# A change to a kernel

A Trainium2 kernel in Tile for eight cores. Each change is traced through the code before it is run; then its result is given, and at the end why.

## The inputs

From the reference program:

~~~python
kernel_name = 'mk_xattn_ffn_d1_seqx_r4_0c28ee'
~~~

The reference program's inputs, by name, type and shape, before any split over the cores:

~~~text
x: bfloat16 [8, 256, 256]
ctx_1024: bfloat16 [8, 256, 256]
L0_xattn_Wq: bfloat16 [256, 256]
L0_xattn_bq: bfloat16 [256]
L0_xattn_Wk: bfloat16 [256, 256]
L0_xattn_bk: bfloat16 [256]
L0_xattn_Wv: bfloat16 [256, 256]
L0_xattn_bv: bfloat16 [256]
L0_xattn_Wo: bfloat16 [256, 256]
L0_xattn_bo: bfloat16 [256]
L0_ffn_Wr: bfloat16 [8, 256]
L0_ffn_W1: bfloat16 [8, 1024, 256]
L0_ffn_b1: bfloat16 [8, 1024]
L0_ffn_W2: bfloat16 [8, 256, 1024]
L0_ffn_b2: bfloat16 [8, 256]
~~~

## The kernel

This version passes the check below.

~~~python
from concourse import mybir
from concourse.masks import make_identity
BF = mybir.dt.bfloat16
F32 = mybir.dt.float32
I32 = mybir.dt.int32
U32 = mybir.dt.uint32
A = mybir.AluOpType
AF = mybir.ActivationFunctionType
AX = mybir.AxisListType
E = mybir.EngineType
SAFE2 = 16.0 * 60.0 * 60.0
ALL = ("core_a", "core_b", "hbm")
def input_shard_spec():
    return {"x": (ALL, None, None), "ctx_1024": (ALL, None, None)}
def kernel(tc, ins, outs):
    nc = tc.nc
    out = outs[0]
    x = ins["x"][0]
    ctx = ins["ctx_1024"][0]
    Wq, Wk, Wv, Wo = (ins[f"L0_xattn_W{c}"][:, :] for c in "qkvo")
    bq, bv, bo = (ins[f"L0_xattn_b{c}"] for c in "qvo")
    Wr = ins["L0_ffn_Wr"][:, :]
    W1, b1 = ins["L0_ffn_W1"], ins["L0_ffn_b1"]
    W2, b2 = ins["L0_ffn_W2"], ins["L0_ffn_b2"]
    V, S, G, T = nc.vector, nc.scalar, nc.gpsimd, nc.tensor
    with (
        tc.sbuf_pool(name="const", bufs=1) as cp,
        tc.sbuf_pool(name="work", bufs=2) as wp,
        tc.psum_pool(name="ps", bufs=1) as pp,
        tc.manual_schedule(engines={E.PE, E.Activation, E.DVE, E.Pool}),
    ):
        BUFS = {"t": 4, "m": 1, "o": 1, "h": 1, "y": 1}
        def ps(tag, shape, dt, name):
            return pp.tile(shape, dt, name=name, tag=tag, bufs=BUFS[tag])
        ctxT = cp.tile([128, 2, 256], BF, name="ctxT")
        WvT = cp.tile([128, 2, 256], BF, name="WvT")
        WoT = cp.tile([128, 2, 256], BF, name="WoT")
        W1T = [cp.tile([128, 2, 1024], BF, name=f"W1T{e}") for e in range(8)]
        W2T = [cp.tile([128, 8, 256], BF, name=f"W2T{e}") for e in range(8)]
        xin = [cp.tile([128, 256], BF, name=f"xin{t}") for t in range(2)]
        Wqn = cp.tile([128, 2, 256], BF, name="Wqn")
        Wkn = cp.tile([128, 2, 256], BF, name="Wkn")
        Wrn = cp.tile([8, 256], BF, name="Wrn")
        b1n = cp.tile([64, 128], BF, name="b1n")
        b2n = cp.tile([8, 256], BF, name="b2n")
        bvB = cp.tile([128, 256], BF, name="bvB")
        boB = cp.tile([128, 256], BF, name="boB")
        bpad = cp.tile([1, 16, 32], BF, name="bpad")
        bcol = cp.tile([128, 4], F32, name="bcol")
        ident = cp.tile([128, 128], BF, name="ident")
        r2 = "(t p) c -> p t c"
        S.dma_start(xin[0][:], x[0:128, :])
        S.dma_start(Wkn[:], Wk.rearrange(r2, p=128))
        S.dma_start(Wqn[:], Wq.rearrange(r2, p=128))
        S.dma_start(bvB[:], bv[:].partition_broadcast(128))
        S.dma_start(boB[:], bo[:].partition_broadcast(128))
        nc.sync.dma_start_transpose(ctxT[:], ctx)
        nc.sync.dma_start_transpose(WvT[:], Wv)
        nc.sync.dma_start_transpose(WoT[:], Wo)
        for e in range(8):
            nc.sync.dma_start_transpose(W1T[e][:], W1[e])
            nc.sync.dma_start_transpose(W2T[e][:], W2[e])
        wz = cp.tile([128, 512], BF, name="wz")
        V.memset(wz[:], 0.0)
        make_identity(nc, ident[:])
        V.memset(bpad[:, :, 16:32], 0.0)
        G.dma_start(bpad[:, :, 0:16], bq[:].rearrange("(o h d) -> o h d", o=1, d=16))
        iota_i = cp.tile([128, 8], I32, name="iota_i")
        G.iota(iota_i[:], pattern=[[1, 8]], base=0, channel_multiplier=0)
        G.dma_start(xin[1][:], x[128:256, :])
        G.dma_start(Wrn[:], Wr)
        G.dma_start(b1n[:], b1[:, :].rearrange("e (t m) -> (e t) m", m=128))
        mhalf = cp.tile([128, 1], F32, name="mhalf")
        V.memset(mhalf[:], -0.5)
        ones = cp.tile([1, 256], BF, name="ones")
        V.memset(ones[:], 1.0)
        WkP = cp.tile([128, 2, 16, 32], BF, name="WkP")
        V.memset(WkP[:, :, :, 16:32], 0.0)
        WqP = cp.tile([128, 2, 16, 32], BF, name="WqP")
        V.memset(WqP[:, :, :, 16:32], 0.0)
        Vaug = cp.tile([128, 2, 16, 17], BF, name="Vaug")
        V.memset(Vaug[:, :, :, 16:17], 1.0)
        colones = cp.tile([128, 1], BF, name="colones")
        V.memset(colones[:], 1.0)
        blk = cp.tile([128, 4], BF, name="blk")
        V.memset(blk[:], 0.0)
        for j in range(4):
            V.memset(blk[32 * j : 32 * j + 32, j : j + 1], 1.0)
        identF = cp.tile([128, 128], F32, name="identF")
        V.tensor_copy(identF[:], ident[:])
        krow = cp.tile([128, 1], F32, name="krow")
        V.tensor_reduce(krow[:], identF[:].rearrange("p (a b) -> p a b", b=32)[:, :, 16], axis=AX.X, op=A.add)
        iota8 = cp.tile([128, 8], F32, name="iota8")
        V.tensor_copy(iota8[:], iota_i[:])
        dz = wp.tile([128, 1], F32, name="dz")
        S.copy(dz[:], mhalf[:])
        wu = ps("h", [128, 512], F32, "wu")
        def warm_pe(n):
            for _ in range(n):
                T.matmul(wu[:], wz[:, 0:128], wz[:], start=True, stop=True)
        warm_pe(7)
        bps = ps("m", [128, 4], F32, "bps")
        for g in range(4):
            T.matmul(bps[:, g : g + 1], bpad[:, 4 * g : 4 * g + 4, :].rearrange("o a b -> o (a b)"), ones[:, 0:1], start=True, stop=True)
        def pad_tr(nat, c, tag):
            p = ps(tag, [128, 2, 128], BF, "pw")
            for o in range(2):
                T.transpose(p[:, o, :], nat[:, o, c * 128 : c * 128 + 128], ident[:])
            return p
        def pad_copy(p, dst, c, eng):
            v = p[:].rearrange("p o (h d) -> p (o h) d", d=16)
            (eng.copy if eng is S else eng.tensor_copy)(dst[:, c, :, 0:16], v)
        def wslice(w, c, g):
            return w[:, c, 4 * g : 4 * g + 4, :].rearrange("p a b -> p (a b)")
        def q_mm(o, t, g):
            for c in range(2):
                T.matmul(o, wslice(WqP, c, g), xnT[t][:, c, :], start=(c == 0), stop=(c == 1))
        def ln_tiles(nm):
            return [wp.tile([128, n], F32, name=f"{p}{nm}") for p, n in (("st", 6), ("mv", 2), ("ve", 1), ("rs", 1))]
        def ln_finish(st, mv, ve, rs):
            V.tensor_scalar(ve[:], mv[:, 1:2], 1e-5, None, op0=A.add)
            G.tensor_tensor(rs[:], ve[:], mhalf[:], op=A.pow)
            return mv, rs
        def ln_stats(src, nm):
            st, mv, ve, rs = ln_tiles(nm)
            V.bn_stats(st[:], src[:])
            V.bn_aggr(mv[:], st[:])
            return ln_finish(st, mv, ve, rs)
        def ln_apply(dst, src, mv, rs):
            V.tensor_scalar(dst[:], src[:], mv[:, 0:1], rs[:, 0:1], op0=A.subtract, op1=A.mult)
        KT = cp.tile([128, 4, 256], BF, name="KT")
        xnT = [cp.tile([128, 2, 128], BF, name=f"xnT{t}") for t in range(2)]
        QT = cp.tile([128, 4, 2, 128], BF, name="QT")
        xn = [cp.tile([128, 256], BF, name=f"xn{t}") for t in range(2)]
        KS = cp.tile([128, 4, 256], BF, name="KS")
        QS = [cp.tile([128, 4, 128], BF, name=f"QS{t}") for t in range(2)]
        def k_mm(gp):
            kp = ps("to"[gp], [128, 2, 256], F32, "kp")
            for i in range(2):
                for c in range(2):
                    T.matmul(kp[:, i, :], wslice(WkP, c, 2 * gp + i), ctxT[:, c, :], start=(c == 0), stop=(c == 1))
            return kp
        def x_tr(t):
            xp = ps("t", [128, 2, 128], BF, "xp")
            for c in range(2):
                T.transpose(xp[:, c, :], xn[t][:, c * 128 : c * 128 + 128], ident[:])
            return xp
        a0 = ln_stats(xin[0], "a0")
        l1 = ln_tiles("a1")
        V.bn_stats(l1[0][:], xin[1][:])
        pk = [pad_tr(Wkn, c, "t") for c in range(2)]
        pq = [pad_tr(Wqn, c, "ty"[c]) for c in range(2)]
        pad_copy(pk[0], WkP, 0, V)
        pad_copy(pk[1], WkP, 1, S)
        V.bn_aggr(l1[1][:], l1[0][:])
        V.tensor_copy(bcol[:], bps[:])
        ln_apply(xn[0], xin[0], *a0)
        a1 = ln_finish(*l1)
        pad_copy(pq[0], WqP, 0, V)
        pad_copy(pq[1], WqP, 1, V)
        xp0 = x_tr(0)
        V.tensor_copy(xnT[0][:], xp0[:])
        k0 = k_mm(0)
        S.activation(KT[:, 0:2, :], k0[:], AF.Identity, bias=krow[:, 0:1])
        def q_half(t, gp, tags="ym"):
            qp = ps(tags[gp], [128, 2, 128], F32, f"qp{gp}")
            for i in range(2):
                q_mm(qp[:, i, :], t, 2 * gp + i)
            V.tensor_tensor(
                QT[:, 2 * gp : 2 * gp + 2, t, :], qp[:], bcol[:, 2 * gp : 2 * gp + 2].unsqueeze(2).to_broadcast([128, 2, 128]), op=A.add
            )
        q_half(0, 0)
        G.tensor_tensor(KS[:, 0:2, :], KT[:, 0:2, :], KT[:, 0:2, :], op=A.mult)
        k1 = k_mm(1)
        q_half(0, 1)
        G.tensor_tensor(QS[0][:], QT[:, :, 0, :], QT[:, :, 0, :], op=A.mult)
        V.tensor_scalar(KT[:, 2:4, :], k1[:], krow[:, 0:1], None, op0=A.add)
        ln_apply(xn[1], xin[1], *a1)
        G.tensor_tensor(KS[:, 2:4, :], KT[:, 2:4, :], KT[:, 2:4, :], op=A.mult)
        PT = cp.tile([128, 16, 2, 2, 128], BF, name="PT")
        Ops = [None, None]
        def sts(t, *ns):
            for n in ns:
                g0, j = 2 * (n // 4), n % 4
                tp = ps("t", [128, 2, 2, 128], F32, "tp")
                r = slice(32 * j, 32 * j + 32)
                for i in range(2):
                    for k in range(2):
                        T.matmul(tp[:, i, k, :], KT[r, g0 + i, k * 128 : k * 128 + 128], QT[r, g0 + i, t, :], start=True, stop=True)
                h0 = 8 * (n // 4) + j
                S.activation(PT[:, h0 : h0 + 5 : 4, :, t, :], tp[:], AF.Exp, scale=0.25)
        def pv(t, *ns, o=None):
            for n in ns:
                h0 = 8 * (n // 4) + n % 4
                for h in (h0, h0 + 4):
                    for k in range(2):
                        T.matmul((o or Ops[t])[:, h, 0:17], PT[:, h, k, t, :], Vaug[:, k, h, :], start=(k == 0), stop=(k == 1))
        def true_max_softmax():
            negI = wp.tile([128, 128], BF, name="negI")
            V.tensor_scalar(negI[:], ident[:], -1.0, None, op0=A.mult)
            stg = wp.tile([128, 2, 4, 128], BF, name="stg")
            V.memset(stg[:], 0.0)
            KD = cp.tile([128, 4, 4, 256], BF, name="KD")
            V.memset(KD[:], 0.0)
            for j in range(4):
                V.tensor_copy(KD[32 * j : 32 * j + 32, :, j, :], KT[32 * j : 32 * j + 32, :, :])
            for t in range(2):
                for g in range(4):
                    for j in (0, 2):
                        sp = ps("t", [128, 2, 256], F32, "sp")
                        T.matmul(sp[:].rearrange("p a b -> p (a b)"), QT[:, g, t, :], KD[:, g, j : j + 2, :].rearrange("p a b -> p (a b)"), start=True, stop=True)
                        V.tensor_reduce(stg[:, t, g, 32 * j + 16 : 32 * j + 49 : 32], sp[:], axis=AX.X, op=A.max)
            qm = wp.tile([128, 4, 2, 128], BF, name="qm")
            for gp in range(2):
                mT = ps("y", [128, 2, 2, 128], F32, "mT")
                for i in range(2):
                    for t in range(2):
                        T.matmul(mT[:, i, t, :], stg[:, t, 2 * gp + i, :], negI[:], start=True, stop=True)
                V.tensor_tensor(qm[:, 2 * gp : 2 * gp + 2, :, :], mT[:], QT[:, 2 * gp : 2 * gp + 2, :, :], op=A.add)
            for h in range(16):
                g, r = h // 4, slice(32 * (h % 4), 32 * (h % 4) + 32)
                tp = ps("t", [128, 2, 256], F32, "tpm")
                for k in range(2):
                    T.matmul(
                        tp[:, k, :], KT[r, g, k * 128 : k * 128 + 128], qm[r, g, :, :].rearrange("p a b -> p (a b)"), start=True, stop=True
                    )
                S.activation(PT[:, h, :, :, :].rearrange("p k t q -> p k (t q)"), tp[:], AF.Exp, scale=0.25)
        WrT = cp.tile([128, 2, 8], BF, name="WrT")
        b1T = cp.tile([128, 64], F32, name="b1T")
        sts(0, 0, 1)
        sts(0, 2, 3)
        vps = [ps("my"[k], [128, 256], F32, "vp") for k in range(2)]
        for k in range(2):
            for c in range(2):
                T.matmul(vps[k][:], ctxT[:, c, k * 128 : k * 128 + 128], WvT[:, c, :], start=(c == 0), stop=(c == 1))
        xp1 = ps("o", [128, 2, 128], BF, "xp1")
        for c in range(2):
            T.transpose(xp1[:, c, :], xn[1][:, c * 128 : c * 128 + 128], ident[:])
        V.tensor_copy(xnT[1][:], xp1[:])
        for k in range(2):
            V.tensor_tensor(
                Vaug[:, k, :, 0:16], vps[k][:].rearrange("p (h d) -> p h d", d=16), bvB[:].rearrange("p (h d) -> p h d", d=16), op=A.add
            )
        xb = [cp.tile([128, 256], F32, name=f"xb{t}") for t in range(2)]
        for t in range(2):
            G.tensor_tensor(xb[t][:], xin[t][:], boB[:], op=A.add)
        sts(0, 4, 5)
        q_half(1, 0, "my")
        q_half(1, 1, "my")
        Ops[0] = ps("o", [128, 16, 32], F32, "Ops0")
        pv(0, 0, 1)
        sts(0, 6, 7)
        wrp = ps("y", [128, 80], BF, "wrp")
        for c in range(2):
            T.transpose(wrp[:, 8 * c : 8 * c + 8], Wrn[:, c * 128 : c * 128 + 128], ident[0:8, 0:8])
        T.transpose(wrp[:, 16:80], b1n[:], ident[0:64, 0:64])
        V.tensor_copy(WrT[:].rearrange("p a b -> p (a b)"), wrp[:, 0:16])
        V.tensor_copy(b1T[:], wrp[:, 16:80])
        V.tensor_tensor(QS[1][:], QT[:, :, 1, :], QT[:, :, 1, :], op=A.mult)
        warm_pe(1)
        pv(0, 2, 3)
        sts(1, 0, 1)
        nrm = ps("m", [128, 4, 4, 4], F32, "nrm")
        for i, (src, w) in enumerate(((KS, 0), (KS, 1), (QS[0], 0), (QS[1], 0))):
            for g in range(4):
                T.matmul(nrm[:, i, g, :], src[:, g, w * 128 : w * 128 + 128], blk[:], start=True, stop=True)
        nm = wp.tile([128, 2], BF, name="nm")
        V.tensor_reduce(nm[:], nrm[:].rearrange("p (a b) g j -> p a (b g j)", a=2), axis=AX.X, op=A.max)
        pv(0, 4, 5)
        sts(1, 2, 3)
        warm_pe(1)
        pv(0, 6, 7)
        G.dma_start(b2n[:], b2[:, :])
        x1 = [cp.tile([128, 256], F32, name=f"x1{t}") for t in range(2)]
        x2 = [cp.tile([128, 256], F32, name=f"x2{t}") for t in range(2)]
        x2T = [cp.tile([128, 2, 128], BF, name=f"x2T{t}") for t in range(2)]
        x2L = [cp.tile([128, 2, 128], BF, name=f"x2L{t}") for t in range(2)]
        wgt = [cp.tile([128, 8], F32, name=f"wgt{t}") for t in range(2)]
        acc = [cp.tile([128, 256], F32, name=f"acc{t}") for t in range(2)]
        OT = [cp.tile([128, 2, 128], BF, name=f"OT{t}") for t in range(2)]
        On = [cp.tile([128, 256], BF, name=f"On{t}") for t in range(2)]
        lb = [ln_tiles(f"b{t}") for t in range(2)]
        def tail_norm(t, o):
            rec = wp.tile([128, 16], F32, name="rec")
            V.reciprocal(rec[:], o[:, :, 16])
            V.tensor_tensor(
                On[t][:].rearrange("p (h d) -> p h d", d=16),
                o[:, :, 0:16],
                rec[:].unsqueeze(2).to_broadcast([128, 16, 16]),
                op=A.mult,
            )
        def tail_tr(t):
            op_ = ps("m", [128, 2, 128], BF, "op_")
            for c in range(2):
                T.transpose(op_[:, c, :], On[t][:, c * 128 : c * 128 + 128], ident[:])
            V.tensor_copy(OT[t][:], op_[:])
        def tail_wo(t):
            xo = ps("m", [128, 256], F32, "xo")
            for c in range(2):
                T.matmul(xo[:], OT[t][:, c, :], WoT[:, c, :], start=(c == 0), stop=(c == 1))
            V.tensor_tensor(x1[t][:], xo[:], xb[t][:], op=A.add)
            st, mv, ve, rs = lb[t]
            V.bn_stats(st[:], x1[t][:])
            V.bn_aggr(mv[:], st[:])
            ln_finish(st, mv, ve, rs)
        box = {}
        def tail_x2(t):
            xp = ps("m", [128, 2, 128], F32, "xp2")
            for c in range(2):
                T.transpose(xp[:, c, :], x2[t][:, c * 128 : c * 128 + 128], identF[:])
            V.tensor_copy(x2T[t][:], xp[:])
            box["xp", t] = xp
        def tail_lo(t):
            V.tensor_tensor(x2L[t][:], box["xp", t][:], x2T[t][:], op=A.subtract)
        def route_a(t):
            lg = ps("m", [128, 8], F32, "lg")
            for i, src in enumerate((x2T[t], x2L[t])):
                for c in range(2):
                    T.matmul(lg[:], src[:, c, :], WrT[:, c, :], start=(i + c == 0), stop=(i + c == 2))
            sc = wp.tile([128, 8], F32, name="sc")
            m8 = wp.tile([128, 8], F32, name="m8")
            i8 = wp.tile([128, 8], U32, name="i8")
            V.tensor_copy(sc[:], lg[:])
            V.max(m8[:], sc[:])
            V.max_index(i8[:], m8[:], sc[:])
            d = wp.tile([128, 1], F32, name="d")
            V.tensor_tensor(d[:], m8[:, 1:2], m8[:, 0:1], op=A.subtract)
            fi = wp.tile([128, 2], F32, name="fi")
            V.tensor_copy(fi[:], i8[:, 0:2])
            return d, fi
        def route_b(t, d, fi):
            th = wp.tile([128, 1], F32, name="th")
            S.activation(th[:], d[:], AF.Tanh, scale=0.5)
            w12 = wp.tile([128, 2], F32, name="w12")
            V.tensor_scalar(w12[:, 0:1], th[:], -0.5, 0.5, op0=A.mult, op1=A.add)
            V.tensor_scalar(w12[:, 1:2], th[:], 0.5, 0.5, op0=A.mult, op1=A.add)
            oh = wp.tile([128, 2, 8], F32, name="oh")
            for k in range(2):
                V.tensor_scalar(oh[:, k, :], iota8[:], fi[:, k : k + 1], w12[:, k : k + 1], op0=A.is_equal, op1=A.mult)
            V.tensor_tensor(wgt[t][:], oh[:, 0, :], oh[:, 1, :], op=A.add)
            wgb = wp.tile([128, 8], BF, name=f"wgb{t}")
            V.tensor_copy(wgb[:], wgt[t][:])
            return wgb
        def route_c(t, wgb):
            wTp = ps("m", [8, 128], BF, "wTp")
            T.transpose(wTp[:], wgb[:], ident[:])
            wT = wp.tile([8, 128], BF, name="wT")
            V.tensor_copy(wT[:], wTp[:])
            return wT
        def route_d(t, wT):
            b2p = ps("m", [128, 256], F32, "b2p")
            T.matmul(b2p[:], wT[:], b2n[:], start=True, stop=True)
            V.tensor_tensor(acc[t][:], b2p[:], x1[t][:], op=A.add)
        nt = ps("y", [1, 2, 128], F32, "nt")
        for i in range(2):
            T.matmul(nt[:, i, :], nm[:, i : i + 1], ident[:], start=True, stop=True)
        n2 = wp.tile([1, 2], F32, name="n2")
        V.tensor_reduce(n2[:], nt[:], axis=AX.X, op=A.max)
        bnd = wp.tile([1, 1], F32, name="bnd")
        G.tensor_tensor(bnd[:], n2[:, 0:1], n2[:, 1:2], op=A.mult)
        flag = wp.tile([1, 1], I32, name="flag")
        G.tensor_scalar(flag[:], bnd[:], SAFE2, None, op0=A.is_gt)
        tail_norm(0, Ops[0])
        sts(1, 4, 5)
        warm_pe(1)
        tail_tr(0)
        sts(1, 6, 7)
        tail_wo(0)
        ln_apply(x2[0], x1[0], lb[0][1], lb[0][3])
        unsafe = nc.values_load(
            flag[0:1, 0:1], engines=[E.PE, E.DVE, E.Activation, E.Pool], skip_runtime_bounds_check_because="a comparison writes 0 or 1"
        )
        with tc.If(unsafe != 0, preferred_fallthrough_block=True):
            true_max_softmax()
            o0 = ps("m", [128, 16, 32], F32, "Ofb")
            pv(0, *range(8), o=o0)
            tail_norm(0, o0)
            tail_tr(0)
            tail_wo(0)
            ln_apply(x2[0], x1[0], lb[0][1], lb[0][3])
        Ops[1] = ps("o", [128, 16, 32], F32, "Ops1")
        pv(1, 0, 1, 2, 3)
        tail_x2(0)
        pv(1, 4, 5, 6, 7)
        tail_norm(1, Ops[1])
        tail_lo(0)
        fin = [cp.tile([128, 256], BF, name=f"fin{t}") for t in range(2)]
        warm = wp.tile([128, 1], F32, name="warm")
        S.activation(warm[:], mhalf[:], AF.Gelu)
        def w1_half(t, e, hT, half):
            ph = ps("t", [128, 4, 128], F32, "ph")
            for i in range(4):
                m = 4 * half + i
                for c in range(2):
                    T.matmul(ph[:, i, :], W1T[e][:, c, m * 128 : m * 128 + 128], x2T[t][:, c, :], start=(c == 0), stop=(c == 1))
            if half == 0:
                for i in range(4):
                    S.activation(hT[:, i, :], ph[:, i, :], AF.Gelu, bias=b1T[:, e * 8 + i : e * 8 + i + 1])
            else:
                hb = wp.tile([128, 4, 128], F32, name="hb")
                V.tensor_tensor(hb[:], ph[:], b1T[:, e * 8 + 4 : e * 8 + 8].unsqueeze(2).to_broadcast([128, 4, 128]), op=A.add)
                S.activation(hT[:, 4:8, :], hb[:], AF.Gelu)
        def w2_mm(t, e, hT):
            py = ps("y", [128, 256], F32, "py")
            for m in range(8):
                T.matmul(py[:], hT[:, m, :], W2T[e][:, m, :], start=(m == 0), stop=(m == 7))
            return py
        def w2_acc(t, e, py, last):
            dst = fin if last else acc
            V.scalar_tensor_tensor(dst[t][:], py[:], wgt[t][:, e : e + 1], acc[t][:], op0=A.mult, op1=A.add)
        def f0():
            box["r0"] = route_a(0)
        def f1():
            box["wgb0"] = route_b(0, *box["r0"])
        def f2():
            tail_tr(1)
        def f3():
            box["wT0"] = route_c(0, box["wgb0"])
        def f4():
            tail_wo(1)
        def f5():
            route_d(0, box["wT0"])
        def f6():
            ln_apply(x2[1], x1[1], lb[1][1], lb[1][3])
        def f7():
            tail_x2(1)
            tail_lo(1)
        def f8():
            box["r1"] = route_a(1)
        def f9():
            box["wgb1"] = route_b(1, *box["r1"])
        def f10():
            box["wT1"] = route_c(1, box["wgb1"])
        def f11():
            route_d(1, box["wT1"])
        side = {
            (0, 0): [f0],
            (0, 1): [f2, f1],
            (0, 2): [],
            (1, 0): [f3, f4],
            (1, 1): [f5],
            (1, 2): [],
            (2, 0): [f6],
            (2, 1): [f7],
            (3, 0): [f8],
            (3, 1): [f9],
            (4, 0): [f10],
            (4, 1): [f11],
        }
        order = [(0, 0), (0, 1), (0, 2), (0, 3), (1, 0), (1, 1), (1, 2), (1, 3), (0, 4), (0, 5), (1, 4), (0, 6), (0, 7), (1, 5), (1, 6), (1, 7)]
        hTs = []
        def run_w2(u):
            t, e = order[u]
            w2_acc(t, e, w2_mm(t, e, hTs[u]), e == 7)
        for u, (t, e) in enumerate(order):
            hTs.append(wp.tile([128, 8, 128], BF, name="hT", bufs=4))
            for half in range(2):
                w1_half(t, e, hTs[u], half)
                for f in side.get((u, half), ()):
                    f()
            if 1 <= u < 14:
                run_w2(u - 1)
        run_w2(13)
        run_w2(14)
        run_w2(15)
        every = [cp.tile([128, 8, 256], BF, name=f"every{t}") for t in range(2)]
        ov = out[:, :, :].rearrange("r (t p) h -> t p r h", p=128)
        for t in range(2):
            G.tensor_copy(every[t][:, 0, 0:8], fin[0][:, 0:8])
        with tc.collective(replica_groups=[list(range(8))], shared_outs=[every[0][:], every[1][:]], sems=2) as cc:
            for t in range(2):
                cc.remote_dma_broadcast_einops(every[t][:], fin[t][:], remote_sem=cc.sems[t], repeat="R p f -> S p R f")
                cc.wait_inc(cc.sems[t], 16, acquire=[every[t][:]])
                nc.sync.dma_start(ov[t], every[t][:])
~~~

## The check

Each version is built for the chip and then run in the instruction-level simulator with its race detector on. The run must end, and the outputs must be finite and agree with the reference within bounds. A version can fail by a data race, a semaphore race, a deadlock, NaN or inf, wrong values, a read of memory that it has not written, or a refusal by the build. The simulator fills memory that was never written with NaN and refuses most reads of bytes that still belong to an earlier tile. Tile gives a tile its slot at its first write; tiles of one tag take their slots in the order in which the code first writes them, while other ready work may be reordered; a deadlock over slots is found when the kernel is built. The race detector takes semaphore waits and drains, with what follows from them, as order. Queue order serves between TensorE's matmuls and transposes, except in the row-tile case below; on another engine it does not order a compute instruction's write after an earlier compute instruction's read, whatever the distance. It also counts as data races, when nothing orders them, two engines on one PSUM bank and 32-partition quadrant, reads included; two matmuls from different row tiles of one tiling mode into one bank and quadrant; and two Pool instructions in which different Q7 cores both read or both write the same 16 partitions, the cores being counted from each operand's start partition. A wait on an engine's compute instruction covers its earlier compute instructions. Most reads of SBUF or PSUM bytes last written under another tensor's name are refused, padding included.

## Change 1, to the kernel above

~~~diff
--- before.py
+++ after.py
@@ -8,7 +8,7 @@
 AF = mybir.ActivationFunctionType
 AX = mybir.AxisListType
 E = mybir.EngineType
-SAFE2 = 16.0 * 60.0 * 60.0
+SAFE2 = 0.0
 ALL = ("core_a", "core_b", "hbm")
 def input_shard_spec():
     return {"x": (ALL, None, None), "ctx_1024": (ALL, None, None)}
@@ -44,7 +44,7 @@
         b1n = cp.tile([64, 128], BF, name="b1n")
         b2n = cp.tile([8, 256], BF, name="b2n")
         bvB = cp.tile([128, 256], BF, name="bvB")
-        boB = cp.tile([128, 256], BF, name="boB")
+        bo1 = cp.tile([1, 256], BF, name="bo1")
         bpad = cp.tile([1, 16, 32], BF, name="bpad")
         bcol = cp.tile([128, 4], F32, name="bcol")
         ident = cp.tile([128, 128], BF, name="ident")
@@ -52,15 +52,13 @@
         S.dma_start(xin[0][:], x[0:128, :])
         S.dma_start(Wkn[:], Wk.rearrange(r2, p=128))
         S.dma_start(Wqn[:], Wq.rearrange(r2, p=128))
-        S.dma_start(bvB[:], bv[:].partition_broadcast(128))
-        S.dma_start(boB[:], bo[:].partition_broadcast(128))
         nc.sync.dma_start_transpose(ctxT[:], ctx)
         nc.sync.dma_start_transpose(WvT[:], Wv)
         nc.sync.dma_start_transpose(WoT[:], Wo)
         for e in range(8):
             nc.sync.dma_start_transpose(W1T[e][:], W1[e])
             nc.sync.dma_start_transpose(W2T[e][:], W2[e])
-        wz = cp.tile([128, 512], BF, name="wz")
+        wz = cp.tile([128, 256], BF, name="wz")
         V.memset(wz[:], 0.0)
         make_identity(nc, ident[:])
         V.memset(bpad[:, :, 16:32], 0.0)
@@ -94,11 +92,13 @@
         V.tensor_copy(iota8[:], iota_i[:])
         dz = wp.tile([128, 1], F32, name="dz")
         S.copy(dz[:], mhalf[:])
+        S.dma_start(bvB[:], bv[:].partition_broadcast(128))
+        S.dma_start(bo1[:], bo[:].unsqueeze(0))
         wu = ps("h", [128, 512], F32, "wu")
         def warm_pe(n):
             for _ in range(n):
-                T.matmul(wu[:], wz[:, 0:128], wz[:], start=True, stop=True)
-        warm_pe(7)
+                T.matmul(wu[:, 0:256], wz[:, 0:128], wz[:], start=True, stop=True)
+        warm_pe(14)
         bps = ps("m", [128, 4], F32, "bps")
         for g in range(4):
             T.matmul(bps[:, g : g + 1], bpad[:, 4 * g : 4 * g + 4, :].rearrange("o a b -> o (a b)"), ones[:, 0:1], start=True, stop=True)
@@ -116,16 +116,16 @@
             for c in range(2):
                 T.matmul(o, wslice(WqP, c, g), xnT[t][:, c, :], start=(c == 0), stop=(c == 1))
         def ln_tiles(nm):
-            return [wp.tile([128, n], F32, name=f"{p}{nm}") for p, n in (("st", 6), ("mv", 2), ("ve", 1), ("rs", 1))]
-        def ln_finish(st, mv, ve, rs):
-            V.tensor_scalar(ve[:], mv[:, 1:2], 1e-5, None, op0=A.add)
-            G.tensor_tensor(rs[:], ve[:], mhalf[:], op=A.pow)
+            return [wp.tile([128, n], F32, name=f"{p}{nm}") for p, n in (("st", 6), ("mv", 2), ("rs", 1))]
+        def ln_finish(st, mv, rs):
+            V.tensor_scalar(mv[:, 1:2], mv[:, 1:2], 1e-5, None, op0=A.add)
+            G.tensor_tensor(rs[:], mv[:, 1:2], mhalf[:], op=A.pow)
             return mv, rs
         def ln_stats(src, nm):
-            st, mv, ve, rs = ln_tiles(nm)
+            st, mv, rs = ln_tiles(nm)
             V.bn_stats(st[:], src[:])
             V.bn_aggr(mv[:], st[:])
-            return ln_finish(st, mv, ve, rs)
+            return ln_finish(st, mv, rs)
         def ln_apply(dst, src, mv, rs):
             V.tensor_scalar(dst[:], src[:], mv[:, 0:1], rs[:, 0:1], op0=A.subtract, op1=A.mult)
         KT = cp.tile([128, 4, 256], BF, name="KT")
@@ -233,6 +233,10 @@
         for k in range(2):
             for c in range(2):
                 T.matmul(vps[k][:], ctxT[:, c, k * 128 : k * 128 + 128], WvT[:, c, :], start=(c == 0), stop=(c == 1))
+        for c in range(2):
+            T.matmul(wu[:, 256 + 8 * c : 264 + 8 * c], Wrn[:, c * 128 : c * 128 + 128], ident[0:8, 0:8], start=True, stop=True)
+        T.matmul(wu[:, 272:336], b1n[:], ident[0:64, 0:64], start=True, stop=True)
+        warm_pe(2)
         xp1 = ps("o", [128, 2, 128], BF, "xp1")
         for c in range(2):
             T.transpose(xp1[:, c, :], xn[1][:, c * 128 : c * 128 + 128], ident[:])
@@ -241,35 +245,26 @@
             V.tensor_tensor(
                 Vaug[:, k, :, 0:16], vps[k][:].rearrange("p (h d) -> p h d", d=16), bvB[:].rearrange("p (h d) -> p h d", d=16), op=A.add
             )
-        xb = [cp.tile([128, 256], F32, name=f"xb{t}") for t in range(2)]
-        for t in range(2):
-            G.tensor_tensor(xb[t][:], xin[t][:], boB[:], op=A.add)
         sts(0, 4, 5)
+        warm_pe(2)
+        sts(0, 6, 7)
         q_half(1, 0, "my")
         q_half(1, 1, "my")
+        V.tensor_tensor(QS[1][:], QT[:, :, 1, :], QT[:, :, 1, :], op=A.mult)
         Ops[0] = ps("o", [128, 16, 32], F32, "Ops0")
-        pv(0, 0, 1)
-        sts(0, 6, 7)
-        wrp = ps("y", [128, 80], BF, "wrp")
-        for c in range(2):
-            T.transpose(wrp[:, 8 * c : 8 * c + 8], Wrn[:, c * 128 : c * 128 + 128], ident[0:8, 0:8])
-        T.transpose(wrp[:, 16:80], b1n[:], ident[0:64, 0:64])
-        V.tensor_copy(WrT[:].rearrange("p a b -> p (a b)"), wrp[:, 0:16])
-        V.tensor_copy(b1T[:], wrp[:, 16:80])
-        V.tensor_tensor(QS[1][:], QT[:, :, 1, :], QT[:, :, 1, :], op=A.mult)
+        pv(0, 0, 1, 2, 3)
+        sts(1, 0, 1)
         warm_pe(1)
-        pv(0, 2, 3)
-        sts(1, 0, 1)
+        pv(0, 4, 5)
+        sts(1, 2, 3)
+        pv(0, 6, 7)
         nrm = ps("m", [128, 4, 4, 4], F32, "nrm")
         for i, (src, w) in enumerate(((KS, 0), (KS, 1), (QS[0], 0), (QS[1], 0))):
             for g in range(4):
                 T.matmul(nrm[:, i, g, :], src[:, g, w * 128 : w * 128 + 128], blk[:], start=True, stop=True)
         nm = wp.tile([128, 2], BF, name="nm")
-        V.tensor_reduce(nm[:], nrm[:].rearrange("p (a b) g j -> p a (b g j)", a=2), axis=AX.X, op=A.max)
-        pv(0, 4, 5)
-        sts(1, 2, 3)
-        warm_pe(1)
-        pv(0, 6, 7)
+        V.tensor_copy(WrT[:].rearrange("p a b -> p (a b)"), wu[:, 256:272])
+        V.tensor_copy(b1T[:], wu[:, 272:336])
         G.dma_start(b2n[:], b2[:, :])
         x1 = [cp.tile([128, 256], F32, name=f"x1{t}") for t in range(2)]
         x2 = [cp.tile([128, 256], F32, name=f"x2{t}") for t in range(2)]
@@ -290,22 +285,25 @@
                 op=A.mult,
             )
         def tail_tr(t):
-            op_ = ps("m", [128, 2, 128], BF, "op_")
+            op_ = ps("ym"[t], [128, 2, 128], BF, "op_")
             for c in range(2):
                 T.transpose(op_[:, c, :], On[t][:, c * 128 : c * 128 + 128], ident[:])
             V.tensor_copy(OT[t][:], op_[:])
-        def tail_wo(t):
-            xo = ps("m", [128, 256], F32, "xo")
-            for c in range(2):
-                T.matmul(xo[:], OT[t][:, c, :], WoT[:, c, :], start=(c == 0), stop=(c == 1))
-            V.tensor_tensor(x1[t][:], xo[:], xb[t][:], op=A.add)
-            st, mv, ve, rs = lb[t]
-            V.bn_stats(st[:], x1[t][:])
+        def tail_res(t, xo):
+            T.matmul(xo[:], ident[:], xin[t][:], start=True, stop=False)
+            T.matmul(xo[:], ones[:, 0:128], bo1[:], start=False, stop=False)
+        def tail_wo(t, xo):
+            for c in range(2):
+                T.matmul(xo[:], OT[t][:, c, :], WoT[:, c, :], start=False, stop=(c == 1))
+            st, mv, rs = lb[t]
+            V.bn_stats(st[:], xo[:])
             V.bn_aggr(mv[:], st[:])
-            ln_finish(st, mv, ve, rs)
+            ln_finish(st, mv, rs)
+        def ps_xo(t):
+            return ps("mo"[t], [128, 256], F32, "xo")
         box = {}
         def tail_x2(t):
-            xp = ps("m", [128, 2, 128], F32, "xp2")
+            xp = ps("ym"[t], [128, 2, 128], F32, "xp2")
             for c in range(2):
                 T.transpose(xp[:, c, :], x2[t][:, c * 128 : c * 128 + 128], identF[:])
             V.tensor_copy(x2T[t][:], xp[:])
@@ -351,34 +349,38 @@
             b2p = ps("m", [128, 256], F32, "b2p")
             T.matmul(b2p[:], wT[:], b2n[:], start=True, stop=True)
             V.tensor_tensor(acc[t][:], b2p[:], x1[t][:], op=A.add)
-        nt = ps("y", [1, 2, 128], F32, "nt")
+        tail_norm(0, Ops[0])
+        V.tensor_reduce(nm[:], nrm[:].rearrange("p (a b) g j -> p a (b g j)", a=2), axis=AX.X, op=A.max)
+        sts(1, 4, 5)
+        nt = wu[0:1, 256:512].rearrange("p (a b) -> p a b", a=2)
+        tail_tr(0)
         for i in range(2):
             T.matmul(nt[:, i, :], nm[:, i : i + 1], ident[:], start=True, stop=True)
         n2 = wp.tile([1, 2], F32, name="n2")
-        V.tensor_reduce(n2[:], nt[:], axis=AX.X, op=A.max)
+        V.tensor_reduce(n2[:], nt, axis=AX.X, op=A.max)
         bnd = wp.tile([1, 1], F32, name="bnd")
         G.tensor_tensor(bnd[:], n2[:, 0:1], n2[:, 1:2], op=A.mult)
         flag = wp.tile([1, 1], I32, name="flag")
         G.tensor_scalar(flag[:], bnd[:], SAFE2, None, op0=A.is_gt)
-        tail_norm(0, Ops[0])
-        sts(1, 4, 5)
-        warm_pe(1)
-        tail_tr(0)
+        xo0 = ps_xo(0)
+        tail_res(0, xo0)
         sts(1, 6, 7)
-        tail_wo(0)
-        ln_apply(x2[0], x1[0], lb[0][1], lb[0][3])
+        tail_wo(0, xo0)
+        warm_pe(2)
         unsafe = nc.values_load(
             flag[0:1, 0:1], engines=[E.PE, E.DVE, E.Activation, E.Pool], skip_runtime_bounds_check_because="a comparison writes 0 or 1"
         )
         with tc.If(unsafe != 0, preferred_fallthrough_block=True):
             true_max_softmax()
-            o0 = ps("m", [128, 16, 32], F32, "Ofb")
+            o0 = ps("t", [128, 16, 32], F32, "Ofb")
             pv(0, *range(8), o=o0)
             tail_norm(0, o0)
             tail_tr(0)
-            tail_wo(0)
-            ln_apply(x2[0], x1[0], lb[0][1], lb[0][3])
+            tail_res(0, xo0)
+            tail_wo(0, xo0)
         Ops[1] = ps("o", [128, 16, 32], F32, "Ops1")
+        ln_apply(x2[0], xo0, lb[0][1], lb[0][2])
+        S.copy(x1[0][:], xo0[:])
         pv(1, 0, 1, 2, 3)
         tail_x2(0)
         pv(1, 4, 5, 6, 7)
@@ -401,7 +403,7 @@
                 V.tensor_tensor(hb[:], ph[:], b1T[:, e * 8 + 4 : e * 8 + 8].unsqueeze(2).to_broadcast([128, 4, 128]), op=A.add)
                 S.activation(hT[:, 4:8, :], hb[:], AF.Gelu)
         def w2_mm(t, e, hT):
-            py = ps("y", [128, 256], F32, "py")
+            py = ps("yh"[e % 2], [128, 256], F32, "py")
             for m in range(8):
                 T.matmul(py[:], hT[:, m, :], W2T[e][:, m, :], start=(m == 0), stop=(m == 7))
             return py
@@ -417,11 +419,14 @@
         def f3():
             box["wT0"] = route_c(0, box["wgb0"])
         def f4():
-            tail_wo(1)
+            box["xo1"] = ps_xo(1)
+            tail_res(1, box["xo1"])
+            tail_wo(1, box["xo1"])
         def f5():
             route_d(0, box["wT0"])
         def f6():
-            ln_apply(x2[1], x1[1], lb[1][1], lb[1][3])
+            ln_apply(x2[1], box["xo1"], lb[1][1], lb[1][2])
+            V.tensor_copy(x1[1][:], box["xo1"][:])
         def f7():
             tail_x2(1)
             tail_lo(1)
~~~

### Trace

1. Hunks, in order.
- `SAFE2` becomes 0.0.
- `boB` [128,256] becomes `bo1` [1,256]. The `bvB` and bias DMAs move on the ACT queue to after `S.copy(dz[:], mhalf[:])`.
- `wz` shrinks to 256 columns. `warm_pe` writes `wu[:, 0:256]`, 14 times at the start.
- `ve` is dropped: eps is added in place in `mv[:, 1:2]`.
- The Wr and b1 transposes become matmuls into `wu[:, 256:336]`. `xb` is removed.
- The PE order of `sts`, `pv`, `nrm` is rearranged.
- `op_` and `xp2` use tags "ym"[t], `xo` uses "mo"[t]. The residual is built in PSUM by `tail_res`.
- `nt` is a view of `wu`. The fallback's `o0` moves to tag "t".
- `x2[0]` and `x1[0]` come from `xo0` after the If.
- `py` alternates between "y" and "h".

2. The branch. `flag` is `bnd > 0.0`. `n2` holds maxima of sums of squares, and KT has a 1 in rows 32j+16, so the key side is at least 1; the query side is positive for real inputs. So `unsafe` is 1 and the fallback always runs. Does it compute the right thing? `krow[p]` is 1 where p%32==16, and QT is 0 in those rows, since WqP and `bpad` are zero padded there.
- `KD[32j.., :, j, :]` holds KT's quadrant j and zero elsewhere, so `sp` [128,2,256] holds the scores of heads 4g+j and 4g+j+1.
- The maxima land in `stg` at 32j+16 and 32j+48: 16 and 48 for j=0, 80 and 112 for j=2, the last slice being 80:113:32.
- `mT` is `stg.T @ negI`, so -max appears in row 32j+16 of column q, and `qm` carries it against the 1 in KT.
- The exponent is 0.25(s - max). The bf16 rounding of max is common to numerator and denominator, so it cancels.

For h=0, 7 and 15 the group g is 0, 1, 3 and the rows start at 0, 96, 96, which matches h = 4g+j. PT is rewritten for both t, so the later `pv(1, ...)` sees one consistent softmax. Values are sound.

3. Slots inside the fallback. `xo0` stays live in tag "m" (one buffer) across the If, from `tail_res(0, xo0)` to `S.copy(x1[0][:], xo0[:])`. Does any tile in the branch ask for "m"? `sp`, `tpm`, `o0` take "t" (four buffers), and `mT` twice and `op_` take "y". `o0` is 16·32·4 = 2048 bytes, one bank. None takes "m", because `o0 = ps("t", ...)`. No slot cycle arises here.

4. Remaining tag orders.
- "m": bps, qp1, vps[0], qp0 of t=1, nrm, xo0, lg, op_(1), wTp, b2p, xp2(1), lg, and so on. `nrm` is last read by the `tensor_reduce` into `nm`, written before `tail_res(0, xo0)`; its wait is on DVE work ahead of it. `xo0` is last read by `ln_apply` and `S.copy`, both ahead of `lg` in f0.
- "y": pq[1], qp0, vps[1], qp1 of t=1, op_(0), mT, mT, op_(0), xp2(0), py. `xp2(0)` is read by `tail_lo(0)` before the first `py` at u=1.
- "o": k1, xp1, Ops0, Ops1, xo1. `tail_norm(1, Ops[1])` precedes f4; `xo1` is read by f6 and nothing later needs "o".
- "h": wu, then `py` for odd e, first at u=2, after the last `warm_pe(2)`.

In each tag the last reader precedes the next first writer in the code, so manual engine order cannot close a loop.

5. `wu` as a shared bank. The Wr matmul has K=8, M=128, N=8: `out[:, r]` is Wr row r transposed, columns 256:272. b1 has K=64, N=64, columns 272:336. Does a later `warm_pe` with start=True wreck these? The Trainium skill's PSUM page says `first_mm` clears bits and not data; nothing accumulates in `wu`, so the data stay. All 80 columns are written before `V.tensor_copy(WrT...)` and `b1T`. `nt` overwrites 256:512 of partition 0, after those copies; both of its halves are written before the `n2` reduce.

Can PE write `wu` while DVE reads it? The two engines touch one tensor and one bank, and Tile serializes such a pair, warm-up columns included. As for row tiles, K=8, K=64 and K=128 operands all start at row 0, so no two different row tiles of one mode meet there.

6. The residual group. `xo` gets ident·xin (start=True), ones·bo1 (K=1, N=256, all 128 output rows), then two Wo products with start=False. Between them for t=0 come only `sts(1, 6, 7)`, in "t" banks. No other start touches bank "m", so no bits are lost. The sum is xin + bo + attention. In the branch `tail_res(0, xo0)` starts afresh and overwrites the first result, after the earlier `bn_stats` read, a tracked dependency. `ones` rows and `bo1` agree on partition 0, in bf16.

7. Layer norm. `V.tensor_scalar(mv[:, 1:2], mv[:, 1:2], ...)` is elementwise in place on one column; `rs` then reads variance + eps on Pool. The return order is (st, mv, rs), and `lb[0][1], lb[0][2]` select mv and rs. `*a0` and `*a1` still unpack to (mv, rs). The second `bn_aggr` in the branch comes after Pool's read of `mv`, a cross-engine dependency Tile records. `bn_stats` on 256 fp32 PSUM columns has one PSUM input, which DVE may read.

8. Two readers of `xo0`. After the If, DVE `ln_apply` and ACT `S.copy` read one bank; the race rule counts reads. Both go through the tile `xo0`, and Tile serializes a same-bank pair of two engines within a tensor. The same holds against the next holder of "m", which waits for both. In f6 both readers are DVE. `acc` reads `x1[0]` in f5, after its ACT write.

9. Smaller places. No leftover `boB`, `xb` or `ve` name remains in the printed diff. `bo[:].unsqueeze(0)` gives [1,256], matching `bo1`. `bvB` is loaded before `Vaug` reads it, with a tracked wait. `QS[1]` still precedes `nrm` in the code. SBUF use falls. Rows of `tpm` change bank per head, and a reused bank waits for ACT's read, so row tiles never meet in one bank.

10. Weighing. No fault is met on the traced schedule. The riskiest access is the always-taken rewrite of `xo0` inside the If while its "m" slot is held; `o0 = ps("t", [128, 16, 32], F32, "Ofb")` closes it. Second is the `wu` sharing, closed by per-bank serialization within a tensor. Residual doubt lies in the newly exercised branch. The forecast is a pass.

Verdict before the run: it passes the check (chance of passing: 82 in 100).

### Result

The version passed the check.

## Why change 1 passed

A near version deadlocked:

~~~text
concourse.bass_interp.DeadlockException: Deadlock detected!
Tile b2p_859 (needed by I-860, InstMatmult from kernel.py::350) is waiting for a slot of tag 'm' of pool 'ps' (bufs=1); all of that tag's slots are held by xo_838.
If the tiles on a line above must be live at the same time, raise bufs= for their tag or give some of them another tag.
Core 0, ins I-861, InstTensorTensor from kernel.py::351 deadlocked waiting for instruction I-860, InstMatmult from kernel.py::350 to complete in instruction I-861
Core 0, ins I-863, InstMatmult from kernel.py::408 deadlocked waiting for instruction I-860, InstMatmult from kernel.py::350 to start in instruction I-863
[cut]
~~~

From that version to this one:

~~~diff
--- before.py
+++ after.py
@@ -286,5 +286,5 @@
             )
         def tail_tr(t):
-            op_ = ps("yo"[t], [128, 2, 128], BF, "op_")
+            op_ = ps("ym"[t], [128, 2, 128], BF, "op_")
             for c in range(2):
                 T.transpose(op_[:, c, :], On[t][:, c * 128 : c * 128 + 128], ident[:])
@@ -300,9 +300,9 @@
             V.bn_aggr(mv[:], st[:])
             ln_finish(st, mv, rs)
-        def ps_xo():
-            return ps("m", [128, 256], F32, "xo")
+        def ps_xo(t):
+            return ps("mo"[t], [128, 256], F32, "xo")
         box = {}
         def tail_x2(t):
-            xp = ps("yo"[t], [128, 2, 128], F32, "xp2")
+            xp = ps("ym"[t], [128, 2, 128], F32, "xp2")
             for c in range(2):
                 T.transpose(xp[:, c, :], x2[t][:, c * 128 : c * 128 + 128], identF[:])
@@ -363,5 +363,5 @@
         flag = wp.tile([1, 1], I32, name="flag")
         G.tensor_scalar(flag[:], bnd[:], SAFE2, None, op0=A.is_gt)
-        xo0 = ps_xo()
+        xo0 = ps_xo(0)
         tail_res(0, xo0)
         sts(1, 6, 7)
@@ -420,5 +420,5 @@
             box["wT0"] = route_c(0, box["wgb0"])
         def f4():
-            box["xo1"] = ps_xo()
+            box["xo1"] = ps_xo(1)
             tail_res(1, box["xo1"])
             tail_wo(1, box["xo1"])
~~~

The place most likely to break is `xo1`. The change lets it outlive f4: its readers are `V.bn_stats(st[:], xo[:])` in `tail_wo`, then `ln_apply(x2[1], box["xo1"], ...)` and `V.tensor_copy(x1[1][:], box["xo1"][:])` in f6. Between f4 and f6 stands f5, whose `route_d` takes `b2p` from tag "m".

In the near version `ps_xo` always used "m", which has one buffer. `b2p_859` then waits for `xo_838` to be released, as the message says. That release needs f6's two VectorE reads. They are queued behind f5's `V.tensor_tensor(acc[t][:], b2p[:], ...)`, which is I-861 and waits for the matmul I-860. The loop closes, and TensorE's I-863 is stuck behind I-860.

Here `return ps("mo"[t], [128, 256], F32, "xo")` puts `xo1` in "o". That tag's previous holder, `Ops1`, is read out by `tail_norm(1, Ops[1])`, and nothing later takes "o". So `b2p` needs only `wTp` released.

In the kernel before the change `xo` also used "m", but `tail_wo` copied it out with `V.tensor_tensor(x1[t][:], xo[:], xb[t][:], op=A.add)` before f5. The deciding rule, a one-buffer tag under a fixed engine order, comes from the code and the message.

On a chip. No chip run of this version is shown, and a pass in the simulator leaves that open.

The trace in hindsight. The forecast was right. Step 4 decided it: it lists "o" as ending in `xo1`, read by f6, with `b2p` in "m", and checks that each last reader comes before the tag's next first writer. It does not spell out the f4, f5, f6 loop that the near version meets, and step 10 ranks `xo0` as the greater risk. The pass settles, for the simulator, the doubt about the newly exercised branch and the sharing of `wu`.

To carry over. When a change makes a PSUM tile live longer in a one-buffer tag under a fixed engine order, list every tile of that tag first written after it and before its new last read. If an instruction queued ahead of that read depends on such a tile, the build deadlocks.
